# A change to a kernel

A Trainium2 kernel in raw Bass. Each change is traced through the code before it is run; then its result is given, and at the end why.

## The inputs

The reference program's inputs, by name, type and shape:

~~~text
L0_attn_x: float32 [8, 512, 128]
L0_attn_Wq: float32 [128, 128]
L0_attn_Wk: float32 [128, 128]
L0_attn_Wv: float32 [128, 128]
L0_ffn_Wqkv: float32 [6, 128, 3072]
L0_ffn_q_scale: float32 [6, 64]
L0_ffn_k_scale: float32 [6, 64]
L0_ffn_Wo: float32 [6, 1024, 128]
L0_ffn_ln_g: float32 [6, 128]
L0_ffn_ln_b: float32 [6, 128]
L0_ffn_W1: float32 [6, 128, 682]
L0_ffn_b1: float32 [6, 682]
L0_ffn_W2: float32 [6, 341, 128]
L0_ffn_b2: float32 [6, 128]
~~~

## The kernel

This version passes the check below. Parts that the changes do not touch are left out, as marked.

~~~python
from contextlib import ExitStack
import numpy as np
import concourse.bass as bass
from concourse import mybir
F32 = mybir.dt.float32
BF16 = mybir.dt.bfloat16
I32 = mybir.dt.int32
ALU = mybir.AluOpType
ACT = mybir.ActivationFunctionType
AX = mybir.AxisListType
P = 128
B, N, C = 8, 512, 128
T = N // P
EPS = 1e-5
GH, GD = 16, 8
# ... lines 16 to 21 stand in the diff
    def __init__(self, sem, per):
        self.sem, self.per = sem, per
    def at(self, batch, n):
        assert 1 <= n <= self.per
        return batch * self.per + self.per + n
    def before(self, batch):
        return batch * self.per + self.per
def rsqrt(eng, y, x, t, steps, batch, n):
    eng.tensor_scalar(y.bitcast(I32), x.bitcast(I32), -0.5, RSQRT_MAGIC, ALU.mult, ALU.add).then_inc(steps.sem, 1)
    for i in range(3):
        eng.wait_ge(steps.sem, steps.at(batch, n + 3 * i + 1))
        eng.tensor_tensor(t, y, y, ALU.mult).then_inc(steps.sem, 1)
        eng.wait_ge(steps.sem, steps.at(batch, n + 3 * i + 2))
        eng.scalar_tensor_tensor(t, t, -0.5, x, ALU.mult, ALU.mult).then_inc(steps.sem, 1)
        eng.wait_ge(steps.sem, steps.at(batch, n + 3 * i + 3))
        eng.scalar_tensor_tensor(y, t, 1.5, y, ALU.add, ALU.mult).then_inc(steps.sem, 1)
    eng.wait_ge(steps.sem, steps.at(batch, n + RSQRT_LINKS))
RSQRT_LINKS = 10
NORM_LINKS = RSQRT_LINKS + 2
def layernorm_part(nc, x_dram, ident_dram, X):
    with ExitStack() as ctx:
        sb = lambda n, s, d=F32: ctx.enter_context(nc.sbuf_tensor(n, s, d))
        sem = lambda n: ctx.enter_context(nc.semaphore(n))
        xt = sb("ln_xt", [P, B * T, C])
        xn = sb("ln_xn", [P, B * T, C])
        ident = sb("ln_ident", [P, P])
        stats = sb("ln_stats", [P, B * T, 6])
        mv = sb("ln_mv", [P, B * T, 2])
        var = sb("ln_var", [P, B * T])
        rstd = sb("ln_rstd", [P, B * T])
        tmp = sb("ln_tmp", [P, B * T])
        tr = ctx.enter_context(nc.psum_tensor("ln_tr", [P, 2, 512], F32))
# ... lines 54 to 58 left out
        def _(sp):
            sp.dma_start(xt[:], x_dram.rearrange("b (t p) c -> p (b t) c", p=P)).then_inc(loaded, 16)
            sp.dma_start(ident[:], ident_dram).then_inc(ident_loaded, 16)
        @block.vector
        def _(dve):
            dve.sem_inc(chain.sem, chain.per)
            dve.wait_ge(loaded, 16)
            for i in range(B * T):
                last = dve.bn_stats(stats[:, i, :], xt[:, i, :])
            last.then_inc(chain.sem, 1)
            dve.wait_ge(chain.sem, chain.at(0, 1))
            for i in range(B * T):
                last = dve.bn_aggr(mv[:, i, :], stats[:, i, :])
            last.then_inc(chain.sem, 1)
            dve.wait_ge(chain.sem, chain.at(0, 2))
            dve.tensor_scalar(var[:], mv[:, :, 1], EPS, None, ALU.add).then_inc(chain.sem, 1)
            dve.wait_ge(chain.sem, chain.at(0, 3))
            rsqrt(dve, rstd[:], var[:], tmp[:], chain, 0, 3)
            for i in range(B * T):
                dve.tensor_scalar(xn[:, i, :], xt[:, i, :], mv[:, i, 0:1], rstd[:, i:i + 1],
                                  ALU.subtract, ALU.mult).then_inc(normed, 1)
        @block.tensor
        def _(pe):
            pe.wait_ge(ident_loaded, 16)
            for b in range(B):
# ... lines 84 to 86 left out
                for t in range(T):
                    last = pe.transpose(tr[:, b % 2, t * P:(t + 1) * P], xn[:, b * T + t, :], ident[:])
                last.then_inc(transposed, 1)
        @block.scalar
        def _(act):
            for b in range(B):
                act.wait_ge(transposed, b + 1)
                act.copy(X[:, b, 1:1 + N], tr[:, b % 2, :]).then_inc(copied, 1)
        @block.gpsimd
        def _(pool):
            pool.memset(X[:, :, 0:1], 0.0)
def global_attention_part(nc, x_dram, w_dram, rope_dram, ident_dram, X, sum_dram, parts_dram, maxes_dram):
    with ExitStack() as ctx:
        sb = lambda n, s, d=F32: ctx.enter_context(nc.sbuf_tensor(n, s, d))
        ps = lambda n, s, d=F32: ctx.enter_context(nc.psum_tensor(n, s, d))
        sem = lambda n: ctx.enter_context(nc.semaphore(n))
        signal = lambda n, per: Signal(sem(n), per)
        w = sb("ga_w", [P, 5, P])
        rope = sb("ga_rope", [P, 2, N])
        ident = sb("ga_ident", [P, P])
        xa = sb("ga_xa", [P, N])
# ... lines 108 to 116 stand in the diff
        pt = sb("ga_pt", [P, 8, 2, N])
        os = sb("ga_os", [P, 2, N])
# ... lines 119 to 127 stand in the diff
        prod_done = signal("ga_prod_done", 4)
        v_ready = signal("ga_v_ready", 1)
        full_ready = signal("ga_full_ready", 6)
        parts_ready = signal("ga_parts_ready", 6)
        parts_out = [signal(f"ga_{n}_parts_out", 16) for n in "qk"]
        stacked = signal("ga_stacked", 16 * 4 * len(TERMS))
        s_ready = signal("ga_s_ready", 64)
        max_done = signal("ga_max_done", 64)
# ... lines 136 to 142 stand in the diff
        os_ready = signal("ga_os_ready", 4)
        ot_ready = signal("ga_ot_ready", 4)
        out_steps = signal("ga_out_steps", 8)
        x_loaded = signal("ga_x_loaded", 16)
        y_ready = signal("ga_y_ready", 1)
        stored = signal("ga_stored", 16)
# ... lines 149 to 255 stand in the diff
                dve.sem_inc(s.sem, s.per)
# ... lines 257 to 341 stand in the diff
INNER = LH * LD
WIN = 32
NW = N // WIN
SPAN = 2 * WIN
HID = C * 4 * 2 // 3
CHUNKS = tuple((k, min(P, HID - k)) for k in range(0, HID, P))
NC_ = len(CHUNKS)
MASKED = -1e30
TINY = 1e-24
V_G, V_BLN, V_B1, V_B2, NVEC = 0, 1, 2, 2 + 2 * NC_, 3 + 2 * NC_
UNITS = 4
def layers_part(nc, X, d):
    with ExitStack() as ctx:
        sb = lambda n, s, dt=F32: ctx.enter_context(nc.sbuf_tensor(n, s, dt))
        ps = lambda n, s, dt=F32: ctx.enter_context(nc.psum_tensor(n, s, dt))
        sem = lambda n: ctx.enter_context(nc.semaphore("ly_" + n))
        signal = lambda n, per: Signal(sem(n), per)
        wqk = sb("ly_wqk", [P, UNITS, 4, P])
        mvo = sb("ly_mvo", [P, LH, P])
        wv_raw = sb("ly_wv", [P, LH // 2, P])
        wo_raw = sb("ly_wo", [P, LH // 2, P])
# ... lines 363 to 367 left out
        ident = sb("ly_ident", [P, P])
        ones = sb("ly_ones", [P, P])
        heads = sb("ly_heads", [P, 32])
# ... lines 371 to 375 left out
        prod = sb("ly_prod", [P, 8, N])
# ... lines 377 to 390 left out
        pt = sb("ly_pt", [P, NW, LH // 2, WIN])
# ... lines 392 to 399 left out
        pj_ps = ps("ly_pj_ps", [P, 2, N])
        nr_ps = ps("ly_nr_ps", [P, N])
        st_ps = ps("ly_st_ps", [P, 2, 512])
        ta_ps = ps("ly_ta_ps", [P, 2, 512])
        to_ps = ps("ly_to_ps", [P, 512])
        consts, init = sem("consts"), sem("init")
# ... lines 406 to 412 left out
        proj_ready = signal("proj_ready", 16)
        sq_done = signal("sq_done", 16)
        prod_done = signal("prod_done", 32)
# ... lines 416 to 424 left out
        s_ready = signal("s_ready", 4)
# ... lines 426 to 454 left out
        def layers(eng, body, new_layer=lambda layer: None, old_layer=lambda layer: None):
            last = LAYERS - 1
            def middle(layer):
                with eng.Fori(2, B) as b:
                    n = layer * B + b
                    body((n, b), (n - 1, b - 1), (n - 2, b - 2, layer), None)
            new_layer(0)
            body((0, 0), None, None, 0)
            body((1, 1), (0, 0), None, None)
            with eng.Fori(0, last) as layer:
                middle(layer)
                n = layer * B + B
                new_layer(layer + 1)
                body((n, 0), (n - 1, B - 1), (n - 2, B - 2, layer), layer + 1)
                body((n + 1, 1), (n, 0), (n - 1, B - 1, layer), None)
# ... lines 470 to 478 left out
        def _(sp):
            for s in (core_loaded, raw_loaded, tail_loaded, kbd_loaded, qp_loaded):
                sp.sem_inc(s.sem, s.per)
# ... lines 482 to 493 left out
            for dst, src in ((tables, d["rot"]), (ident, d["ident"]), (heads, d["heads"]), (pick, d["pick"]), (ones, d["ones"]),
                             (mask, d["mask"]), (identb, d["identb"])):
                sp.dma_start(dst[:], src).then_inc(consts, 16)
            load_raw(0)
            load_tail(0)
            sp.wait_ge(init, 2)
            def new_layer(layer):
                if isinstance(layer, int) and layer == 0:
                    return
                sp.wait_ge(proj_ready.sem, proj_ready.at(layer * B - 1, proj_ready.per))
                load_core(layer)
                load_raw(layer)
            def old_layer(layer):
                sp.wait_ge(x2_done.sem, x2_done.before(layer * B + B))
                load_tail(layer + 1)
            def body(core, tail, ffn, fresh):
                if core is None:
                    return
                n, _ = core
                for g in range(UNITS):
                    sp.wait_ge(rot_done.sem, rot_done.at(n, 4 * g + 2))
                    for p in range(2):
                        for half in range(2):
                            sp.dma_start(qp[64 * half:64 * half + 64, g % 2, p], qr[64 * p:64 * p + 64, half]).then_inc(qp_loaded.sem, 16)
                    sp.wait_ge(kn_done.sem, kn_done.at(n, 2 * g + 2))
                    for p in range(2):
                        for z in range(2):
                            for half in range(2):
                                src, dst = 64 * p + 32 * z, 64 * half + 32 * z
                                sp.dma_start(kbd[dst:dst + 32, p, z, WIN:], kn[src:src + 32, half]).then_inc(kbd_loaded.sem, 16)
            layers(sp, body, new_layer, old_layer)
        @block.tensor
        def _(pe):
            for s in (mvo_ready, proj_ready, ns_ready, ss_ready, r_ready, s_ready, t_ready, xtr_ready, u_ready,
                      att_ready, mean_ready, var_ready, rb_ready, h_ready, ffn_ready):
                pe.sem_inc(s.sem, s.per)
            pe.wait_ge(consts, 16 * 7)
            def new_layer(layer):
                pe.wait_ge(core_loaded.sem, core_loaded.at(layer, core_loaded.per))
            def body(core, tail, ffn, fresh):
                n, place = core or (None, None)
                m, tail_place = tail or (None, None)
                q, ffn_place, layer = ffn or (None, None, None)
                def project(g, *tiles):
                    if g == 0:
                        pe.wait_ge(xs_ready.sem, xs_ready.at(n, 2))
                    for i in tiles:
                        k = 4 * g + i - 2
                        if k < 0:
                            pe.wait_ge(prod_done.sem, prod_done.before(n))
# ... lines 544 to 548 left out
                def square_sums(g):
# ... lines 550 to 554 left out
                    for i in range(4):
                        last = pe.matmul(nr_ps[32 * i:32 * i + 32, :], heads[:], sq[:, i, :], start=True, stop=True)
                    last.then_inc(ns_ready.sem, 1)
                def sums_by_token(g):
                    pe.wait_ge(ns_copied.sem, ns_copied.at(n, g + 1))
                    for t in range(T):
                        last = pe.matmul(nr_ps[:, 8 * t:8 * t + 8], nsum[:, t * P:(t + 1) * P], pick[:], start=True, stop=True)
                    last.then_inc(ss_ready.sem, 1)
                def spread_norms(g):
                    pe.wait_ge(rn_steps.sem, rn_steps.at(n, (g + 1) * NORM_LINKS))
                    for t in range(T):
                        last = pe.transpose(nr_ps[:, t * P:(t + 1) * P],
                                            rnx[:, t].rearrange("p h d -> p (h d)"), ident[:])
                    last.then_inc(r_ready.sem, 1)
                def scores(g, n=n):
# ... lines 570 to 579 left out
                    for t in range(T):
                        for p in range(2):
                            for c in range(4):
                                w, at = 4 * t + c, 256 * (t % 2) + 128 * p
                                last = pe.matmul(st_ps[32 * c:32 * c + 32, t // 2, at:at + 128], qp[:, g % 2, p, WIN * w:WIN * w + WIN],
                                                 kbd[:, p, :, WIN * w:WIN * w + SPAN], start=False, stop=True, skip_group_check=True)
                    last.then_inc(s_ready.sem, 1)
                def token_transposes(r):
# ... lines 588 to 591 left out
                    for i in range(8):
                        w = 8 * r + i
                        for z in range(2):
                            last = pe.matmul(st_ps[64 * z:64 * z + SPAN, i // 4, (i % 4) * P:(i % 4 + 1) * P],
                                             xs[:, WIN * w:WIN * w + SPAN], ident[:], start=True, stop=True)
                    last.then_inc(xtr_ready.sem, 1)
                def prob_transposes(g, n=n):
# ... lines 599 to 605 left out
                    for hp in range(2):
                        for t in range(T):
                            last = pe.transpose(st_ps[:, hp, t * P:(t + 1) * P], sx[:, g % 2, t, 2 * hp:2 * hp + 2, :], ident[:])
# ... lines 609 to 747 left out
                def products(g, *tiles):
                    for i in tiles:
                        dve.wait_ge(sq_done.sem, sq_done.at(n, 4 * g + i + 1))
                        for table, k in unit_tables(i):
                            if g == 0:
                                dve.wait_ge(rot_done.sem, rot_done.before(n))
                            elif i % 2 == 0:
                                dve.wait_ge(rot_done.sem, rot_done.at(n, 4 * (g - 1) + i + 2))
                            dve.tensor_tensor(prod[:, k, :], pj_ps[:, i % 2, :], rot[:, table, :], ALU.mult).then_inc(prod_done.sem, 1)
# ... lines 757 to 850 left out
        def _(act):
# ... lines 852 to 855 left out
            def body(core, tail, ffn, fresh):
# ... lines 857 to 887 left out
                def exponentials(g, n=n):
                    act.wait_ge(s_less.sem, s_less.at(n, g + 1))
                    act.activation(sx[:, g % 2], sx[:, g % 2], ACT.Exp).then_inc(p_exp.sem, 1)
# ... lines 891 to 965 left out
        def _(pool):
            for s in (rot_done, s_less, p_ready):
                pool.sem_inc(s.sem, s.per)
            def body(core, tail, ffn, fresh):
                n, place = core or (None, None)
                m, tail_place = tail or (None, None)
                q, ffn_place, layer = ffn or (None, None, None)
                def rotate(g, *tiles):
                    for i in tiles:
                        pool.wait_ge(prod_done.sem, prod_done.at(n, 8 * g + 4 * (i // 2) + 4))
                        if i < 2:
                            if g >= 2:
                                pool.wait_ge(s_ready.sem, s_ready.at(n, g - 1))
                            elif tail is not None:
                                pool.wait_ge(s_ready.sem, s_ready.at(m, g + 3))
                            dst = qr[:, i, :]
                            if g == 0:
                                pool.wait_ge(qp_loaded.sem, qp_loaded.before(n))
                            else:
                                pool.wait_ge(qp_loaded.sem, qp_loaded.at(n, 16 * 4 * g))
                        else:
                            if g == 0:
                                pool.wait_ge(kn_done.sem, kn_done.before(n))
                            else:
                                pool.wait_ge(kn_done.sem, kn_done.at(n, 2 * g))
                            dst = kr[:, i % 2, :]
                        k = 2 * i
                        pool.tensor_tensor(dst, prod[:, k, :], prod[:, k + 1, :], ALU.add if i % 2 else ALU.subtract).then_inc(rot_done.sem, 1)
                def less_max(g, n=n):
                    pool.wait_ge(s_max.sem, s_max.at(n, g + 1))
                    pool.tensor_tensor(sx[:, g % 2], sx[:, g % 2], smax[:, g % 2].unsqueeze(3).to_broadcast([P, T, 4, SPAN]),
                                       ALU.subtract).then_inc(s_less.sem, 1)
                def normal_probs(g, n=n):
                    pool.wait_ge(p_sum.sem, p_sum.at(n, 2 * g + 2))
                    pool.tensor_tensor(sx[:, g % 2], sx[:, g % 2], rsum[:, g % 2].unsqueeze(3).to_broadcast([P, T, 4, SPAN]),
                                       ALU.mult).then_inc(p_ready.sem, 1)
                C_, T_, F_ = core is not None, tail is not None, ffn is not None
                if C_: rotate(0, 0, 1)
                if T_: normal_probs(2, m)
                if C_: rotate(0, 2, 3)
                if T_: less_max(3, m)
                if C_: rotate(1, 0, 1)
                if T_: normal_probs(3, m)
                if C_: rotate(1, 2, 3); less_max(0); rotate(2, 0, 1); normal_probs(0); rotate(2, 2, 3)
                if C_: less_max(1); rotate(3, 0, 1); normal_probs(1); rotate(3, 2, 3); less_max(2)
            layers(pool, body)
def final_part(nc, sum_dram, ident_dram, X, out_dram):
    with ExitStack() as ctx:
        sb = lambda n, s: ctx.enter_context(nc.sbuf_tensor(n, s, F32))
        sem = lambda n: ctx.enter_context(nc.semaphore(n))
        part = sb("fi_part", [P, B * T, C])
        res = sb("fi_res", [P, B * T, C])
        ident = sb("fi_ident", [P, P])
        xt = sb("fi_xt", [P, 2, N])
        tr = ctx.enter_context(nc.psum_tensor("fi_tr", [P, 2, 512], F32))
        loaded, copied, transposed, added, stored = (sem("fi_" + n) for n in ("loaded", "copied", "transposed", "added", "stored"))
# ... lines 1022 to 1024 left out
        def _(sp):
            sp.dma_start(part[:], rows(sum_dram)).then_inc(loaded, 16)
            sp.dma_start(ident[:], ident_dram).then_inc(loaded, 16)
            for b in range(B):
                sp.wait_ge(added, b + 1)
                sp.dma_start(rows(out_dram)[:, b * T:(b + 1) * T], res[:, b * T:(b + 1) * T]).then_inc(stored, 16)
            sp.wait_ge(stored, 16 * B)
        @block.scalar
        def _(act):
            for b in range(B):
                if b >= 2:
                    act.wait_ge(transposed, b - 1)
                act.copy(xt[:, b % 2, :], X[:, b, 1:1 + N]).then_inc(copied, 1)
        @block.tensor
        def _(pe):
            pe.wait_ge(loaded, 32)
            for b in range(B):
# ... lines 1042 to 1044 left out
                for t in range(T):
                    last = pe.transpose(tr[:, b % 2, t * P:(t + 1) * P], xt[:, b % 2, t * P:(t + 1) * P], ident[:])
                last.then_inc(transposed, 1)
        @block.vector
        def _(dve):
            dve.wait_ge(loaded, 32)
            for b in range(B):
                dve.wait_ge(transposed, b + 1)
                dve.tensor_tensor(res[:, b * T:(b + 1) * T].rearrange("p t c -> p (t c)"), tr[:, b % 2, :],
                                  part[:, b * T:(b + 1) * T].rearrange("p t c -> p (t c)"), ALU.add).then_inc(added, 1)
def program(nc, a):
    with nc.sbuf_tensor("x_all", [P, B, 1 + N], F32) as X:
        layernorm_part(nc, a["x"], a["ident"], X)
        global_attention_part(nc, a["x"], a["ga_w"], a["ga_rope"], a["ident"], X, a["sum"], a["ga_parts"], a["ga_maxes"])
        layers_part(nc, X, a)
        final_part(nc, a["sum"], a["ident"], X, a["out"])
def rope_tables():
    f = np.float32
    inv = np.power(f(10000.0), (f(-2.0) * np.arange(GD // 2, dtype=f) / f(GD)).astype(f)).astype(f)
    ang = np.arange(N, dtype=f)[:, None] * inv[None]
    cos, sin = (np.tile(np.repeat(g(ang), 2, axis=-1).T, (GH, 1)) for g in (np.cos, np.sin))
    sign = np.where(np.arange(P) % 2 == 0, -1, 1).astype(f)
    return np.ascontiguousarray(np.stack([cos, sin * sign[:, None]], axis=1).astype(f))
def rotation_tables():
# ... lines 1069 to 1072 left out
    scale = np.power(((half + f(0.4 * LD)) / f(1.4 * LD))[None], ((t - N // 2) / f(WIN // 2))[:, None]).astype(f)
    four = [f(8.0) * np.cos(ang) * scale, f(8.0) * np.sin(ang) * scale, np.cos(ang) / scale, np.sin(ang) / scale]
    return np.ascontiguousarray(np.stack([np.tile(a.T, (4, 1)) for a in four], axis=1).astype(f))
def score_mask():
# ... lines 1077 to 1079 left out
    first = (np.arange(P)[:, None] >= WIN) | (k[None] >= WIN)
    m = np.zeros((P, T, 4, SPAN), np.float32)
    m[:] = np.where(seen, 0, MASKED)[:, None, None]
    m[:, 0] = np.where(seen & first, 0, MASKED)[:, None]
    return m.reshape(P, 2, 512)
def constants():
# ... lines 1086 to 1089 left out
    return {
        "ident": np.eye(P, dtype=np.float32),
        "ones": np.full((P, P), 1.0 / C, np.float32),
        "heads": (p[:, None] // 32 == np.arange(32)[None] % 4).astype(np.float32),
# ... lines 1094 to 1099 left out
def laid_out(i):
# ... lines 1101 to 1103 left out
    qkv = a["L0_ffn_Wqkv"].reshape(LAYERS, C, 3, LH, LD)
    qk = qkv[:, :, :2].reshape(LAYERS, C, 2, UNITS, 4, 2, HALF).transpose(0, 1, 3, 2, 5, 4, 6)
    pair = lambda m: m.reshape(LAYERS, LH // 2, P, C).transpose(0, 2, 1, 3)
    w2 = np.zeros((LAYERS, NC_, P, C), np.float32)
    vec = np.zeros((LAYERS, P, NVEC), np.float32)
    for c, (k, w) in enumerate(CHUNKS):
# ... lines 1110 to 1114 left out
    vec[:, :, V_G], vec[:, :, V_BLN], vec[:, :, V_B2] = a["L0_ffn_ln_g"], a["L0_ffn_ln_b"], a["L0_ffn_b2"]
    return {
        "x": a["L0_attn_x"],
        "ga_w": np.stack([wq, wq[:, swap], wk, wk[:, swap], wv], axis=1),
        "wqk": qk.reshape(LAYERS, C, UNITS, 4, P),
        "wv": pair(qkv[:, :, 2].reshape(LAYERS, C, INNER).transpose(0, 2, 1)),
        "wo": pair(a["L0_ffn_Wo"]),
        "w1": a["L0_ffn_W1"],
        "w2": w2.transpose(0, 2, 1, 3),
        "vec": vec,
        "gains": gains,
    }
def kernel(**inputs):
    import ml_dtypes
    import concourse.bacc as bacc
    from concourse.bass_utils import run_bass_kernel_spmd
    nc = bacc.Bacc("TRN2", target_bir_lowering=False, num_devices=1)
    arrays = {**laid_out(inputs), **constants()}
    for n in ("mask", "identb"):
        arrays[n] = arrays[n].astype(ml_dtypes.bfloat16)
# ... lines 1135 to 1141 stand in the diff
    return r.results[0]["out_dram"]
~~~

## The check

Each version is built for the chip and then run in the instruction-level simulator with its race detector on. The run must end, and the outputs must be finite and agree with the reference within bounds. A version can fail by a data race, a semaphore race, a deadlock, NaN or inf, wrong values, a read of memory that it has not written, or a refusal by the build. The simulator fills memory that was never written with NaN and refuses most reads of bytes that still belong to an earlier tile.

## Change 1, to the kernel above

~~~diff
--- before.py
+++ after.py
@@ -16,6 +16,7 @@
 GROUPS = 4
 TERMS = ((0, 0), (0, 1), (1, 0), (1, 1), (0, 2), (2, 0))
 KROWS = len(TERMS) * GD
+FIRST = 7
 AROWS = KROWS + 3
 RSQRT_MAGIC = float(0x5F3759DF)
 class Signal:
@@ -108,9 +109,9 @@
         prod = sb("ga_prod", [P, 4, N])
         full = sb("ga_full", [P, 2, 3, N])
         parts = sb("ga_parts", [P, 2, 3, N], BF16)
-        qs = sb("ga_qs", [P, GH // 2, N], BF16)
-        ks = sb("ga_ks", [P, GH // 2, N], BF16)
-        va = sb("ga_va", [P, T, GH, 32])
+        qs = sb("ga_qs", [P, 2, GH // 2, N], BF16)
+        ks = sb("ga_ks", [P, 2, GH // 2, N], BF16)
+        va = sb("ga_va", [P, 2, T, GH, 32])
         mx = sb("ga_mx", [P, GH * T])
         mfull = sb("ga_mfull", [GH * T, 3, P])
         mparts = sb("ga_mparts", [GH * T, 3, P], BF16)
@@ -119,9 +120,10 @@
         rec = sb("ga_rec", [P, T, 4])
         xraw = sb("ga_xraw", [P, T, C])
         y = sb("ga_y", [P, T, C])
+        f_ps = ps("ga_f_ps", [P, 2, N])
         s_ps = ps("ga_s_ps", [P, 4, N])
-        pv_ps = ps("ga_pv_ps", [P, 2, N])
-        aux_ps = ps("ga_aux_ps", [P, 2, N])
+        pv_ps = ps("ga_pv_ps", [P, N])
+        aux_ps = ps("ga_aux_ps", [P, N])
         consts, init = sem("ga_consts"), sem("ga_init")
         xa_ready = signal("ga_xa_ready", 1)
         proj_ready = signal("ga_proj_ready", 5)
@@ -136,7 +138,7 @@
         mt_ready = signal("ga_mt_ready", 1)
         m_steps = signal("ga_m_steps", 6)
         m_out = signal("ga_m_out", 16)
-        m_rows = signal("ga_m_rows", 16 * GH)
+        m_rows = [signal(f"ga_m_rows_{n}", 32) for n in ("first", "rest")]
         st_ready = signal("ga_st_ready", 32)
         exp_done = signal("ga_exp_done", 32)
         pv_done = signal("ga_pv_done", 16)
@@ -149,107 +151,149 @@
         block = ctx.enter_context(nc.Block())
         def place(h):
             return 64 * (h % 2), h // 2
+        def batches(eng, body):
+            body(0, 0, None, None)
+            with eng.Fori(0, B // 2 - 1) as i:
+                body(2 * i + 1, 1, 2 * i, 0)
+                body(2 * i + 2, 0, 2 * i + 1, 1)
+            body(B - 1, 1, B - 2, 0)
+            body(None, None, B - 1, 1)
         @block.sync
         def _(sp):
-            for s in (*parts_out, stacked, m_out, m_rows, x_loaded, stored):
+            for s in (*parts_out, stacked, m_out, *m_rows, x_loaded, stored):
                 sp.sem_inc(s.sem, s.per)
             sp.dma_start(w[:], w_dram).then_inc(consts, 16)
             sp.dma_start(rope[:], rope_dram).then_inc(consts, 16)
             sp.dma_start(ident[:], ident_dram).then_inc(consts, 16)
             sp.wait_ge(init, 3)
-            with sp.Fori(0, B) as b:
-                sp.wait_ge(y_ready.sem, y_ready.before(b))
-                sp.dma_start(xraw[:], x_dram[bass.ds(b, 1)].rearrange("o (t p) c -> p (o t) c", p=P)).then_inc(x_loaded.sem, 16)
-                for a in range(2):
-                    sp.wait_ge(parts_ready.sem, parts_ready.at(b, 3 * a + 3))
-                    sp.dma_start(parts_dram[bass.ds(b, 1), :, a].rearrange("o p c n -> (o p) c n"), parts[:, a]).then_inc(parts_out[a].sem, 16)
-                sp.wait_ge(st_ready.sem, st_ready.before(b))
-                for a, dst in ((0, qs), (1, ks)):
-                    sp.wait_ge(parts_out[a].sem, parts_out[a].at(b, 16))
-                    for z in range(2):
-                        for j, term in enumerate(TERMS):
-                            at = 64 * z + GD * j
-                            src = parts_dram[bass.ds(b, 1), :, a, term[a]].rearrange("o (hp z d) n -> z d (o hp) n", z=2, d=GD)
-                            sp.dma_start(dst[at:at + GD], src[z]).then_inc(stacked.sem, 16)
-                sp.wait_ge(m_steps.sem, m_steps.at(b, 6))
-                sp.dma_start(maxes_dram[bass.ds(b, 1)].rearrange("o r c n -> (o r) c n"), mparts[:]).then_inc(m_out.sem, 16)
-                sp.wait_ge(m_out.sem, m_out.at(b, 16))
-                for z in range(2):
-                    src = maxes_dram[bass.ds(b, 1)].rearrange("o (hp z t) c n -> z c (o hp) t n", z=2, t=T)[z]
-                    for hp in range(GH // 2):
-                        sp.dma_start(qs[64 * z + KROWS:64 * z + AROWS, hp].rearrange("c (t n) -> c t n", t=T), src[:, hp]).then_inc(m_rows.sem, 16)
-                sp.wait_ge(y_ready.sem, y_ready.at(b, 1))
-                sp.dma_start(sum_dram[bass.ds(b, 1)].rearrange("o (t p) c -> p (o t) c", p=P), y[:]).then_inc(stored.sem, 16)
+            def body(n, slot, b, old):
+                if b is not None:
+                    sp.wait_ge(y_ready.sem, y_ready.before(b))
+                    sp.dma_start(xraw[:], x_dram[bass.ds(b, 1)].rearrange("o (t p) c -> p (o t) c", p=P)).then_inc(x_loaded.sem, 16)
+                if n is not None:
+                    for a in range(2):
+                        sp.wait_ge(parts_ready.sem, parts_ready.at(n, 3 * a + 3))
+                        sp.dma_start(parts_dram[bass.ds(n, 1), :, a].rearrange("o p c n -> (o p) c n"), parts[:, a]).then_inc(parts_out[a].sem, 16)
+                    if b is not None:
+                        sp.wait_ge(st_ready.sem, st_ready.before(b))
+                    for a, dst in ((0, qs), (1, ks)):
+                        sp.wait_ge(parts_out[a].sem, parts_out[a].at(n, 16))
+                        for z in range(2):
+                            for j, term in enumerate(TERMS):
+                                at = 64 * z + GD * j
+                                src = parts_dram[bass.ds(n, 1), :, a, term[a]].rearrange("o (hp z d) n -> z d (o hp) n", z=2, d=GD)
+                                sp.dma_start(dst[at:at + GD, slot], src[z]).then_inc(stacked.sem, 16)
+                    sp.wait_ge(m_steps.sem, m_steps.at(n, 6))
+                    sp.dma_start(maxes_dram[bass.ds(n, 1)].rearrange("o c r n -> (o r) c n"), mparts[:]).then_inc(m_out.sem, 16)
+                    sp.wait_ge(m_out.sem, m_out.at(n, 16))
+                    src = maxes_dram[bass.ds(n, 1)].rearrange("o c (hp z t) n -> z c (o hp) (t n)", z=2, t=T)
+                    for part, heads in enumerate((slice(0, 2), slice(2, GH // 2))):
+                        for z in range(2):
+                            sp.dma_start(qs[64 * z + KROWS:64 * z + AROWS, slot, heads], src[z][:, heads]).then_inc(m_rows[part].sem, 16)
+                if b is not None:
+                    sp.wait_ge(y_ready.sem, y_ready.at(b, 1))
+                    sp.dma_start(sum_dram[bass.ds(b, 1)].rearrange("o (t p) c -> p (o t) c", p=P), y[:]).then_inc(stored.sem, 16)
+            batches(sp, body)
             sp.wait_ge(stored.sem, stored.before(B))
         @block.tensor
         def _(pe):
             for s in (proj_ready, s_ready, mt_ready, st_ready, pv_done, ot_ready):
                 pe.sem_inc(s.sem, s.per)
             pe.wait_ge(consts, 48)
-            with pe.Fori(0, B) as b:
-                pe.wait_ge(xa_ready.sem, xa_ready.at(b, 1))
-                pe.wait_ge(out_steps.sem, out_steps.before(b))
-                for i in range(4):
-                    if i >= 2:
-                        pe.wait_ge(prod_done.sem, prod_done.at(b, i - 1))
-                    pe.matmul(aux_ps[:, i % 2, :], w[:, i, :], xa[:], start=True, stop=True).then_inc(proj_ready.sem, 1)
-                pe.wait_ge(prod_done.sem, prod_done.at(b, 3))
-                for t in range(T):
-                    last = pe.matmul(aux_ps[:, 0, t * P:(t + 1) * P], xa[:, t * P:(t + 1) * P], w[:, 4, :], start=True, stop=True)
-                last.then_inc(proj_ready.sem, 1)
-                pe.wait_ge(stacked.sem, stacked.at(b, stacked.per))
-                for i in range(GH * T):
+            def body(n, slot, b, old):
+                def projections():
+                    pe.wait_ge(xa_ready.sem, xa_ready.at(n, 1))
+                    if b is not None:
+                        pe.wait_ge(m_steps.sem, m_steps.at(b, 1))
+                    for i in range(4):
+                        if i:
+                            pe.wait_ge(prod_done.sem, prod_done.at(n, i))
+                        pe.matmul(aux_ps[:], w[:, i, :], xa[:], start=True, stop=True).then_inc(proj_ready.sem, 1)
+                    pe.wait_ge(prod_done.sem, prod_done.at(n, 4))
+                    for t in range(T):
+                        last = pe.matmul(aux_ps[:, t * P:(t + 1) * P], xa[:, t * P:(t + 1) * P], w[:, 4, :], start=True, stop=True)
+                    last.then_inc(proj_ready.sem, 1)
+                def first(i):
                     z, hp = place(i // T)
                     t = i % T
-                    if i < 4:
-                        pe.wait_ge(exp_done.sem, exp_done.before(b))
+                    if i == 0:
+                        pe.wait_ge(stacked.sem, stacked.at(n, stacked.per))
+                    if i < 2:
+                        pe.wait_ge(max_done.sem, max_done.before(n))
                     else:
-                        pe.wait_ge(max_done.sem, max_done.at(b, i - 3))
-                    pe.matmul(s_ps[:, i % 4, :], qs[z:z + KROWS, hp, t * P:(t + 1) * P], ks[z:z + KROWS, hp, :],
+                        pe.wait_ge(max_done.sem, max_done.at(n, i - 1))
+                    pe.matmul(f_ps[:, i % 2, :], qs[z:z + KROWS, slot, hp, t * P:(t + 1) * P], ks[z:z + KROWS, slot, hp, :],
                               start=True, stop=True).then_inc(s_ready.sem, 1)
-                pe.wait_ge(max_done.sem, max_done.at(b, 64))
-                pe.wait_ge(prod_done.sem, prod_done.at(b, 4))
-                pe.matmul(aux_ps[0:GH * T, 1, 0:P], mx[:], ident[:], start=True, stop=True).then_inc(mt_ready.sem, 1)
-                def pv(q):
+                def transposed_maxima():
+                    pe.wait_ge(max_done.sem, max_done.at(n, 64))
+                    if b is None:
+                        pe.wait_ge(v_ready.sem, v_ready.at(n, 1))
+                    else:
+                        pe.wait_ge(out_steps.sem, out_steps.at(b, 8))
+                    pe.matmul(aux_ps[0:GH * T, 0:P], mx[:], ident[:], start=True, stop=True).then_inc(mt_ready.sem, 1)
+                def second(q, c):
+                    z, hp = place(4 * (q // T) + c)
+                    kt, pair = q % T, 2 * q + c // 2
+                    if q == 0 and c == 0:
+                        pe.wait_ge(m_rows[0].sem, m_rows[0].at(b, 32))
+                    if q == T and c == 0:
+                        pe.wait_ge(m_rows[1].sem, m_rows[1].at(b, 32))
+                    if c % 2 == 0:
+                        if pair < 2:
+                            pe.wait_ge(exp_done.sem, exp_done.before(b))
+                        else:
+                            pe.wait_ge(exp_done.sem, exp_done.at(b, pair - 1))
+                    mm = pe.matmul(s_ps[:, 2 * (pair % 2) + c % 2, :], ks[z:z + AROWS, old, hp, kt * P:(kt + 1) * P],
+                                   qs[z:z + AROWS, old, hp, :], start=True, stop=True)
+                    if c % 2 == 1:
+                        mm.then_inc(st_ready.sem, 1)
+                def pv(q, c):
                     j, kt = q // T, q % T
-                    pe.wait_ge(exp_done.sem, exp_done.at(b, 2 * q + 2))
-                    if kt == 0 and j >= 2:
-                        pe.wait_ge(os_ready.sem, os_ready.at(b, j - 1))
-                    for c in range(4):
-                        last = pe.matmul(pv_ps[32 * c:32 * c + 32, j % 2, :], va[:, kt, 4 * j + c, :],
-                                         pt[:, (2 * q + c // 2) % 8, c % 2, :], start=(kt == 0), stop=(kt == T - 1),
-                                         skip_group_check=True)
-                    last.then_inc(pv_done.sem, 1)
+                    if c == 0:
+                        pe.wait_ge(exp_done.sem, exp_done.at(b, 2 * q + 2))
+                        if q == 0:
+                            pe.wait_ge(v_ready.sem, v_ready.at(b, 1))
+                            pe.wait_ge(os_ready.sem, os_ready.before(b))
+                        elif kt == 0:
+                            pe.wait_ge(os_ready.sem, os_ready.at(b, j))
+                    mm = pe.matmul(pv_ps[32 * c:32 * c + 32, :], va[:, old, kt, 4 * j + c, :], pt[:, (2 * q + c // 2) % 8, c % 2, :],
+                                   start=(kt == 0), stop=(kt == T - 1), skip_group_check=True)
+                    if c == 3:
+                        mm.then_inc(pv_done.sem, 1)
                 def out(j):
                     pe.wait_ge(os_ready.sem, os_ready.at(b, j + 1))
-                    if j >= 2:
-                        pe.wait_ge(out_steps.sem, out_steps.at(b, 2 * j - 2))
-                    elif j == 1:
+                    if j:
+                        pe.wait_ge(out_steps.sem, out_steps.at(b, 2 * j))
+                    elif n is not None:
+                        pe.wait_ge(v_ready.sem, v_ready.at(n, 1))
+                    else:
                         pe.wait_ge(m_steps.sem, m_steps.at(b, 1))
-                    else:
-                        pe.wait_ge(v_ready.sem, v_ready.at(b, 1))
                     for t in range(T):
-                        last = pe.transpose(aux_ps[:, j % 2, t * P:(t + 1) * P], os[:, j % 2, t * P:(t + 1) * P], ident[:])
+                        last = pe.transpose(aux_ps[:, t * P:(t + 1) * P], os[:, j % 2, t * P:(t + 1) * P], ident[:])
                     last.then_inc(ot_ready.sem, 1)
-                pe.wait_ge(m_rows.sem, m_rows.at(b, m_rows.per))
-                pe.wait_ge(v_ready.sem, v_ready.at(b, 1))
-                for q in range(16):
-                    j, kt = q // T, q % T
+                if n is not None:
+                    projections()
+                if b is None:
+                    for i in range(GH * T):
+                        first(i)
+                else:
+                    for q in range(16):
+                        for c in range(4):
+                            i = 2 * 4 * (q - FIRST) + 2 * c
+                            front = n is not None and 0 <= i < GH * T
+                            if front: first(i)
+                            second(q, c)
+                            if front: first(i + 1)
+                            if q >= 1:
+                                pv(q - 1, c)
+                        if q >= 5 and q % 4 == 1:
+                            out(q // 4 - 1)
                     for c in range(4):
-                        z, hp = place(4 * j + c)
-                        pair = 2 * q + c // 2
-                        if c % 2 == 0 and pair >= 2:
-                            pe.wait_ge(exp_done.sem, exp_done.at(b, pair - 1))
-                        mm = pe.matmul(s_ps[:, 2 * (pair % 2) + c % 2, :], ks[z:z + AROWS, hp, kt * P:(kt + 1) * P],
-                                       qs[z:z + AROWS, hp, :], start=True, stop=True)
-                        if c % 2 == 1:
-                            mm.then_inc(st_ready.sem, 1)
-                    if q >= 1:
-                        pv(q - 1)
-                    if q >= 5 and q % 4 == 1:
-                        out(q // 4 - 1)
-                pv(15)
-                out(3)
+                        pv(15, c)
+                    out(3)
+                if n is not None:
+                    transposed_maxima()
+            batches(pe, body)
         @block.vector
         def _(dve):
             for s in (prod_done, max_done, m_steps, out_steps):
@@ -257,85 +301,127 @@
             dve.memset(va[:], 0.0).then_inc(init, 1)
             dve.memset(ks[:], 1.0).then_inc(init, 1)
             dve.wait_ge(init, 2)
-            dve.memset(va[:, :, :, GD:GD + 1], 1.0).then_inc(init, 1)
+            dve.memset(va[:, :, :, :, GD:GD + 1], 1.0).then_inc(init, 1)
             dve.wait_ge(consts, 48)
-            with dve.Fori(0, B) as b:
-                dve.wait_ge(full_ready.sem, full_ready.before(b))
-                for i in range(4):
-                    dve.wait_ge(proj_ready.sem, proj_ready.at(b, i + 1))
-                    dve.tensor_tensor(prod[:, i, :], aux_ps[:, i % 2, :], rope[:, i % 2, :], ALU.mult).then_inc(prod_done.sem, 1)
-                dve.wait_ge(mt_ready.sem, mt_ready.before(b))
-                for i in range(GH * T):
-                    dve.wait_ge(s_ready.sem, s_ready.at(b, i + 1))
-                    dve.tensor_reduce(mx[:, i:i + 1], s_ps[:, i % 4, :], AX.X, ALU.max).then_inc(max_done.sem, 1)
-                dve.wait_ge(mt_ready.sem, mt_ready.at(b, 1))
-                dve.wait_ge(m_out.sem, m_out.before(b))
-                dve.tensor_scalar(mfull[:, 0, :], aux_ps[0:GH * T, 1, 0:P], -1.0, None, ALU.mult).then_inc(m_steps.sem, 1)
-                for c in range(3):
-                    dve.wait_ge(m_steps.sem, m_steps.at(b, 2 * c + 1))
-                    dve.tensor_copy(mparts[:, c, :], mfull[:, c, :]).then_inc(m_steps.sem, 1)
-                    if c < 2:
-                        dve.wait_ge(m_steps.sem, m_steps.at(b, 2 * c + 2))
-                        dve.tensor_tensor(mfull[:, c + 1, :], mfull[:, c, :], mparts[:, c, :], ALU.subtract).then_inc(m_steps.sem, 1)
-                dve.wait_ge(y_ready.sem, y_ready.before(b))
-                dve.wait_ge(stored.sem, stored.before(b))
-                for j in range(GROUPS):
+            def body(n, slot, b, old):
+                def products():
+                    dve.wait_ge(full_ready.sem, full_ready.before(n))
+                    for i in range(4):
+                        dve.wait_ge(proj_ready.sem, proj_ready.at(n, i + 1))
+                        dve.tensor_tensor(prod[:, i, :], aux_ps[:], rope[:, i % 2, :], ALU.mult).then_inc(prod_done.sem, 1)
+                    dve.wait_ge(mt_ready.sem, mt_ready.before(n))
+                def maxima(step):
+                    for i in range(8 * step, 8 * step + 8):
+                        dve.wait_ge(s_ready.sem, s_ready.at(n, i + 1))
+                        dve.tensor_reduce(mx[:, i:i + 1], f_ps[:, i % 2, :], AX.X, ALU.max).then_inc(max_done.sem, 1)
+                def cut_maxima():
+                    dve.wait_ge(mt_ready.sem, mt_ready.at(n, 1))
+                    dve.wait_ge(m_out.sem, m_out.before(n))
+                    dve.tensor_scalar(mfull[:, 0, :], aux_ps[0:GH * T, 0:P], -1.0, None, ALU.mult).then_inc(m_steps.sem, 1)
+                    for c in range(3):
+                        dve.wait_ge(m_steps.sem, m_steps.at(n, 2 * c + 1))
+                        dve.tensor_copy(mparts[:, c, :], mfull[:, c, :]).then_inc(m_steps.sem, 1)
+                        if c < 2:
+                            dve.wait_ge(m_steps.sem, m_steps.at(n, 2 * c + 2))
+                            dve.tensor_tensor(mfull[:, c + 1, :], mfull[:, c, :], mparts[:, c, :], ALU.subtract).then_inc(m_steps.sem, 1)
+                def output(j):
+                    if j == 0:
+                        dve.wait_ge(y_ready.sem, y_ready.before(b))
+                        dve.wait_ge(stored.sem, stored.before(b))
                     dve.wait_ge(ot_ready.sem, ot_ready.at(b, j + 1))
-                    o = aux_ps[:, j % 2, :].rearrange("p (t c e) -> p t c e", t=T, c=4)
+                    o = aux_ps[:].rearrange("p (t c e) -> p t c e", t=T, c=4)
                     if j:
                         dve.wait_ge(out_steps.sem, out_steps.at(b, 2 * j))
                     dve.reciprocal(rec[:], o[:, :, :, GD]).then_inc(out_steps.sem, 1)
                     dve.wait_ge(out_steps.sem, out_steps.at(b, 2 * j + 1))
                     dve.tensor_tensor(y[:, :, 32 * j:32 * j + 32].rearrange("p t (c d) -> p t c d", d=GD), o[:, :, :, 0:GD],
                                       rec[:].unsqueeze(3).to_broadcast([P, T, 4, GD]), ALU.mult).then_inc(out_steps.sem, 1)
+                if n is not None:
+                    products()
+                if b is not None:
+                    output(0)
+                for step in range(8):
+                    if n is not None:
+                        maxima(step)
+                    if b is not None and FIRST + step in (10, 14):
+                        output((FIRST + step - 6) // 4)
+                if b is not None:
+                    output(3)
+                if n is not None:
+                    cut_maxima()
+            batches(dve, body)
         @block.scalar
         def _(act):
             for s in (parts_ready, v_ready, exp_done, os_ready):
                 act.sem_inc(s.sem, s.per)
             act.wait_ge(init, 3)
-            with act.Fori(0, B) as b:
-                act.wait_ge(pv_done.sem, pv_done.before(b))
-                for a in range(2):
-                    act.wait_ge(parts_out[a].sem, parts_out[a].before(b))
-                    for c in range(3):
-                        act.wait_ge(full_ready.sem, full_ready.at(b, 3 * a + c + 1))
-                        act.copy(parts[:, a, c, :], full[:, a, c, :]).then_inc(parts_ready.sem, 1)
-                act.wait_ge(proj_ready.sem, proj_ready.at(b, 5))
-                act.copy(va[:, :, :, 0:GD], aux_ps[:, 0, :].rearrange("p (t h d) -> p t h d", t=T, h=GH)).then_inc(v_ready.sem, 1)
+            def body(n, slot, b, old):
+                def cut(a, c):
+                    if n is None:
+                        return
+                    if c == 0:
+                        act.wait_ge(parts_out[a].sem, parts_out[a].before(n))
+                    act.wait_ge(full_ready.sem, full_ready.at(n, 3 * a + c + 1))
+                    act.copy(parts[:, a, c, :], full[:, a, c, :]).then_inc(parts_ready.sem, 1)
+                def copy_v():
+                    if n is None:
+                        return
+                    if b is not None:
+                        act.wait_ge(pv_done.sem, pv_done.before(b))
+                    act.wait_ge(proj_ready.sem, proj_ready.at(n, 5))
+                    act.copy(va[:, slot, :, :, 0:GD], aux_ps[:].rearrange("p (t h d) -> p t h d", t=T, h=GH)).then_inc(v_ready.sem, 1)
                 def take(j):
                     act.wait_ge(pv_done.sem, pv_done.at(b, 4 * j + 4))
                     if j >= 2:
                         act.wait_ge(ot_ready.sem, ot_ready.at(b, j - 1))
                     else:
                         act.wait_ge(ot_ready.sem, ot_ready.before(b))
-                    act.copy(os[:, j % 2, :], pv_ps[:, j % 2, :]).then_inc(os_ready.sem, 1)
-                for pair in range(32):
-                    act.wait_ge(st_ready.sem, st_ready.at(b, pair + 1))
-                    if pair >= 8 and pair % 2 == 0:
-                        act.wait_ge(pv_done.sem, pv_done.at(b, pair // 2 - 3))
-                    act.activation(pt[:, pair % 8], s_ps[:, 2 * (pair % 2):2 * (pair % 2) + 2, :], ACT.Exp,
-                                   scale=float(GD) ** -0.5).then_inc(exp_done.sem, 1)
-                    if pair >= 10 and pair % 8 == 2:
-                        take(pair // 8 - 1)
-                take(3)
+                    act.copy(os[:, j % 2, :], pv_ps[:]).then_inc(os_ready.sem, 1)
+                def exponentials(*pairs):
+                    if b is None:
+                        return
+                    for pair in pairs:
+                        act.wait_ge(st_ready.sem, st_ready.at(b, pair + 1))
+                        if pair >= 8 and pair % 2 == 0:
+                            act.wait_ge(pv_done.sem, pv_done.at(b, pair // 2 - 3))
+                        if pair < 8 and pair % 2 == 0:
+                            act.wait_ge(pv_done.sem, pv_done.before(b))
+                        act.activation(pt[:, pair % 8], s_ps[:, 2 * (pair % 2):2 * (pair % 2) + 2, :], ACT.Exp,
+                                       scale=float(GD) ** -0.5).then_inc(exp_done.sem, 1)
+                        if pair >= 9 and pair % 8 == 1:
+                            take(pair // 8 - 1)
+                cut(0, 0); cut(0, 1); copy_v(); cut(0, 2)
+                exponentials(0, 1)
+                cut(1, 0)
+                exponentials(2)
+                cut(1, 1)
+                exponentials(3)
+                cut(1, 2)
+                exponentials(*range(4, 32))
+                if b is not None:
+                    take(3)
+            batches(act, body)
         @block.gpsimd
         def _(pool):
             for s in (xa_ready, full_ready, y_ready):
                 pool.sem_inc(s.sem, s.per)
-            with pool.Fori(0, B) as b:
-                pool.wait_ge(proj_ready.sem, proj_ready.before(b))
-                pool.tensor_copy(xa[:], X[:, bass.ds(b, 1), 1:1 + N].rearrange("p o n -> p (o n)")).then_inc(xa_ready.sem, 1)
-                pool.wait_ge(parts_ready.sem, parts_ready.before(b))
-                for a in range(2):
-                    pool.wait_ge(prod_done.sem, prod_done.at(b, 2 * a + 2))
-                    pool.tensor_tensor(full[:, a, 0, :], prod[:, 2 * a, :], prod[:, 2 * a + 1, :], ALU.add).then_inc(full_ready.sem, 1)
-                    for c in range(2):
-                        pool.wait_ge(full_ready.sem, full_ready.at(b, 3 * a + c + 1))
-                        pool.wait_ge(parts_ready.sem, parts_ready.at(b, 3 * a + c + 1))
-                        pool.tensor_tensor(full[:, a, c + 1, :], full[:, a, c, :], parts[:, a, c, :], ALU.subtract).then_inc(full_ready.sem, 1)
-                pool.wait_ge(x_loaded.sem, x_loaded.at(b, 16))
-                pool.wait_ge(out_steps.sem, out_steps.at(b, 8))
-                pool.tensor_tensor(y[:], y[:], xraw[:], ALU.add).then_inc(y_ready.sem, 1)
+            def body(n, slot, b, old):
+                if n is not None:
+                    pool.wait_ge(proj_ready.sem, proj_ready.before(n))
+                    pool.tensor_copy(xa[:], X[:, bass.ds(n, 1), 1:1 + N].rearrange("p o n -> p (o n)")).then_inc(xa_ready.sem, 1)
+                    pool.wait_ge(parts_ready.sem, parts_ready.before(n))
+                    for a in range(2):
+                        pool.wait_ge(prod_done.sem, prod_done.at(n, 2 * a + 2))
+                        pool.tensor_tensor(full[:, a, 0, :], prod[:, 2 * a, :], prod[:, 2 * a + 1, :], ALU.add).then_inc(full_ready.sem, 1)
+                        for c in range(2):
+                            pool.wait_ge(full_ready.sem, full_ready.at(n, 3 * a + c + 1))
+                            pool.wait_ge(parts_ready.sem, parts_ready.at(n, 3 * a + c + 1))
+                            pool.tensor_tensor(full[:, a, c + 1, :], full[:, a, c, :], parts[:, a, c, :], ALU.subtract).then_inc(full_ready.sem, 1)
+                if b is not None:
+                    pool.wait_ge(x_loaded.sem, x_loaded.at(b, 16))
+                    pool.wait_ge(out_steps.sem, out_steps.at(b, 8))
+                    pool.tensor_tensor(y[:], y[:], xraw[:], ALU.add).then_inc(y_ready.sem, 1)
+            batches(pool, body)
 LAYERS = 6
 LH, LD = 16, 64
 HALF = LD // 2
@@ -1135,7 +1221,7 @@
     arrays = {n: np.ascontiguousarray(v) for n, v in arrays.items()}
     aps = {n: nc.dram_tensor("in_" + n, v.shape, mybir.dt.from_np(v.dtype), kind="ExternalInput").ap() for n, v in arrays.items()}
     for n, shape, dt, kind in (("sum", (B, N, C), F32, "Internal"), ("ga_parts", (B, P, 2, 3, N), BF16, "Internal"),
-                               ("ga_maxes", (B, GH * T, 3, P), BF16, "Internal"), ("out", (B, N, C), F32, "ExternalOutput")):
+                               ("ga_maxes", (B, 3, GH * T, P), BF16, "Internal"), ("out", (B, N, C), F32, "ExternalOutput")):
         aps[n] = nc.dram_tensor(n + "_dram", shape, dt, kind=kind).ap()
     program(nc, aps)
     r = run_bass_kernel_spmd(nc, [{"in_" + n: v for n, v in arrays.items()}], core_ids=[0])
~~~

### Trace

1. Hunks in order.
   - `FIRST = 7` is added.
   - `qs`, `ks` and `va` gain a slot dim of 2.
   - PSUM gets `f_ps` (2 banks), while `pv_ps` and `aux_ps` shrink to one bank each.
   - `m_rows` becomes two signals of 32.
   - `batches` drives every engine with (n, slot, b, old).
   - SP: slot in the stacking DMAs; `maxes_dram` becomes (B, 3, 64, P); four row DMAs replace sixteen.
   - PE: `first(n)` is interleaved with `second(b)` and `pv(b)`; `aux_ps` has one bank.
   - DVE: `maxima(n)` is mixed with `output(b)`.
   - ACT: `cut` and `copy_v` for n are mixed with exponentials for b.
   - Pool: n first, then `y` of b.

2. Space. PSUM is 2+4+1+1 = 8 banks of 2 KiB, exactly the eight there are. SBUF growth is 8+8+8 KiB. The GA tensors come to about 126 KiB and X to 16 KiB, far below 208 KiB.

3. Trips of `batches`. n runs 0; (1,2),(3,4),(5,6) for i=0..2; 7; None. b runs None; 0..5; 6; 7. Slot is n%2 and old is b%2, and both are Python ints. Each batch is seen once as n and once as b.

4. DMA counts. Stacking issues 2·2·6 = 24 DMAs, and 24·16 = 384 equals `16 * 4 * len(TERMS)`. Each `m_rows[part]` gets two DMAs (z=0,1), so 32 equals its per. Could increments of a later batch meet a PE wait? SP issues rows of n only after `m_steps.at(n, 6)`. That follows PE's `transposed_maxima` of n, which PE issues after all its `m_rows` waits on b. `stacked` of n+1 likewise follows `m_steps.at(n, 6)`. The semaphores are ordered.

5. Layout of the maxima. mx column i is 4h+t with h = 2·hp+z, so row r is (hp z t), matching `"o c (hp z t) n -> z c (o hp) (t n)"`. t steps 128 and n steps 1, so (t n) merges to 512. Is `(o hp)` legal, with o stride 24576 against 8·1024? o has size 1, and the retained `X[:, bass.ds(n, 1), 1:1 + N].rearrange("p o n -> p (o n)")` merges a size-1 dim of stride 513 over 512 in the same way. Destination rows 48..50 of each half have [3, heads, 512] on both sides. Part 0 holds hp 0,1, which is heads 0..3 and q=0..3; part 1 is awaited at q=4. The values line up.

6. Slot reuse. For n=3, stacking into slot 1 waits on `st_ready.before(b)` with b=2, so all `second` of batch 1 are done. PE completes matmuls in program order, so `first` of batch 1 is done too. The row DMAs come later still. `va[:, 1]` waits on `pv_done.before(2)`, meaning pv of batch 1 is done. At n=1, b=0, these waits need only the seeds, and slot 1 has had no reader.

7. Initial contents. `dve.memset(ks[:], 1.0)` covers both slots, so the rows past KROWS are 1. `va` is zeroed, and `va[:, :, :, :, GD:GD + 1]` sets the ones in both slots (free dims 2,4,16,1, which fit a 4-D pattern). SP and ACT wait for init 3. `first` reads 48 rows, all stacked; `second` reads 51, with the last three from `m_rows`. No unwritten row is read.

8. `f_ps`. `first(i)` writes bank i%2 after `max_done.at(n, i - 1)`, which is the maximum of i-2. For i<2, `before(n)` covers the last batch. With b present, i = 8(q-7)+2c: q=7 gives 0..7 and q=14 gives 56..63, while q=15 gives 64 and is skipped. All 64 are issued, eight for each of DVE's `step`s.

9. `s_ps` and `pt`. Pair p waits for `exp_done` p-1, so pair p-2 has been read. `pt[p % 8]` for p≥8 waits on `pv_done` p//2-3: p=8 needs 1, which is pv(0), the reader of pairs 0 and 1. For p<8, the new line `pv_done.before(b)` guards reuse across batches.

10. `pv_ps` with one bank. Could ACT's `take` and PE's next group deadlock? At q=4, PE issues second(4,3) (pair 9), then pv(3,3), making `pv_done` 4. ACT does pair 9, then take(0), which needs 4, and gives os_ready 1. At q=5, pv(4,0) needs exp_done 10 and os_ready 1, both available. Middle: take(1) follows pair 17 and needs pv_done 8, given at q=8. take(2) follows pair 25 and needs 12, given at q=12. The last, take(3), follows pair 31 and needs pv(15). Batch starts use `os_ready.before(b)`. The four column writers lie in different quadrants, and `start` at kt=0 clears only its own quadrant, so interleaving by c keeps the sums.

11. `os`. take(2) needs ot_ready 1, from out(0) at q=5; take(3) needs 2, from out(1) at q=9. j<2 uses `ot_ready.before(b)`. These agree with the two `os` slots.

12. `aux_ps`, one bank, in PE order.
   - projections: wait on `m_steps.at(b, 1)` (DVE has read b's maxima), then prod_done i before each next matmul, and 4 before V.
   - out(0): waits on `v_ready.at(n, 1)`.
   - out(j): waits on out_steps 2j, that is, both reads by output(j-1).
   - `transposed_maxima`: waits on out_steps 8.
   - With b None it waits on v_ready instead; with n None, out(0) waits on `m_steps.at(b, 1)`.
   Each change of user has a completed reader, so no bank conflict is found.

13. Is DVE order compatible? It runs products, output(0), maxima 0..3, output(1), maxima 4..7, output(2), output(3), cut. PE gives out(0) at q=5, before first(0) at q=7, and out(1) at q=9, before the q=10 firsts. out(2) at q=13 needs out_steps 4, from output(1) after step 3. out(3) needs 6, after step 7. Neither engine waits on something the other issues later.

14. ACT order. copy_v needs proj_ready 5, which needs only DVE products and xa. cut(0,1) needs full 2, which needs parts 1. cut(1,0) comes after pair 1 and needs full 4 from Pool, whose a=0 chain needs only parts 2. Pair 2 needs second(1), which needs exp_done 1. Stacking finishes after cut(1,2), and ACT reaches that after pair 3, well before q=7. There is no cycle.

15. SP, Pool and the `y` chain. output(0) of b needs `stored.before(b)`; SP's store of b-1 stands in its previous body, behind `m_steps.at(n-1, 6)`. Pool's y(b-1) likewise precedes xa(n). `xraw` reload waits on `y_ready.before(b)`. `rec` reuse across batches is ordered through `y_ready`, which follows out_steps 8. mfull, mparts, mx and prod keep their m_steps, m_out, mt_ready and full_ready waits. The loop closes.

16. Weighing. No fault was found. The riskiest new access is the shared `aux_ps` bank, in particular projections of n after b's maxima, closed by `pe.wait_ge(m_steps.sem, m_steps.at(b, 1))`. Residual risk lies in builder handling of expressions such as `2 * i + 1` and of the four-free-dim memset. The forecast is a pass.

Verdict before the run: it passes the check (chance of passing: 88 in 100).

### Result

The version passed the check.

## Why change 1 passed

A near version deadlocked:

~~~text
DeadlockException: Deadlock detected!
simulate(): machine quiescent with 29 timeline(s) still parked — deadlock:
  Core 0: PE waits for ACT, ACT waits for PE.
  The program has branches, so an instruction said to be still to come may never run.
  Core 0: PE is stuck at I-911 (Matmult, kernel.py:259): ga_os_ready (Sem127) is 4 and must be >= 5. ACT I-3752 
~~~

From that version to this one:

~~~diff
--- before.py
+++ after.py
@@ -389,5 +389,5 @@
                         act.activation(pt[:, pair % 8], s_ps[:, 2 * (pair % 2):2 * (pair % 2) + 2, :], ACT.Exp,
                                        scale=float(GD) ** -0.5).then_inc(exp_done.sem, 1)
-                        if pair >= 10 and pair % 8 == 2:
+                        if pair >= 9 and pair % 8 == 1:
                             take(pair // 8 - 1)
                 cut(0, 0); cut(0, 1); copy_v(); cut(0, 2)
~~~

The easiest place to break is the handshake over the single bank `pv_ps`. PE issues `second(q, c)` and then `pv(q - 1, c)`. At q=5, c=0, `pv(4, 0)` needs `os_ready.at(b, 1)`, and it stands before `second(5, 1)`, which posts `st_ready` for pair 10. So ACT must do `take(0)` before it waits for pair 10.

The line `if pair >= 9 and pair % 8 == 1:` does that. Pair 9 is posted by `second(4, 3)`, and `take(0)` needs `pv_done` 4, posted by `pv(3, 3)`; PE reaches both before `pv(4, 0)`. Pairs 17 and 25 repeat this with `pv_done` 8 and 12.

The near version took after pair 10. ACT then waits for `st_ready` 11 while PE waits for `os_ready`. The message fits batch 0: 0·4+4+1 = 5 is needed and only the seed 4 is there. The ACT side is cut off in the message, so its wait for pair 10 is read from the code.

Before the change, `pair % 8 == 2` was safe: PE issued all of q's scores before `pv(q - 1)`, and two `pv_ps` banks confined the wait to `j >= 2`. The rule comes from the code: an in-order queue cannot post what stands behind its own wait.

On a chip. No chip run of this version is shown, and a pass in the simulator leaves that open.

The trace in hindsight. The forecast was right. Step 10 decided it: pair 9, `pv_done` 4, then `pv(4,0)` with exp_done 10 and os_ready 1. It did not note that `second(5, 1)` stands behind that wait, which makes pair 9 the last safe place.

Step 14 is false in two phrases. "needs only DVE products and xa": the projections also wait on `m_steps.at(b, 1)` when b exists. "whose a=0 chain needs only parts 2": it also waits on `prod_done.at(n, 2)` and its own `full_ready` counts. Those are supplied earlier, so no cycle follows.

The result settles the doubts of step 16 about `2 * i + 1` and the memset pattern, and step 5's merge of a size-1 dim, for this build. No deciding step rested on left-out lines.

To carry over. When matmuls of two chains are interleaved more finely and an accumulator loses its second bank, find the first matmul that waits for the evacuation, and check that the evacuating engine needs nothing the tensor queue issues after it.
